# A change to a kernel

A Trainium2 kernel in raw Bass. Each change is traced through the code before it is run; then its result is given, and at the end why.

## The inputs

From the reference program:

~~~python
kernel_name = 'mk_seq_postln_d2_jaxref_r8_0b02cb'
~~~

The reference program's inputs, by name, type and shape:

~~~text
L0_attn_x: float32 [32, 256, 128]
L0_attn_W_in: float32 [256, 128]
L0_attn_conv_w: float32 [128, 4]
L0_attn_conv_b: float32 [128]
L0_attn_W_dt: float32 [128, 128]
L0_attn_b_dt: float32 [128]
L0_attn_A_log: float32 [128, 16]
L0_attn_Bp: float32 [128, 16]
L0_attn_Cp: float32 [128, 16]
L0_attn_Dp: float32 [128]
L0_attn_W_out: float32 [128, 128]
L0_ffn_w1_w: float32 [512, 128]
L0_ffn_w1_s: float32 [512]
L0_ffn_w2_w: float32 [512, 128]
L0_ffn_w2_s: float32 [512]
L0_ffn_h1_w: float32 [512, 512]
L0_ffn_h1_s: float32 [512]
L0_ffn_h2_w: float32 [512, 512]
L0_ffn_h2_s: float32 [512]
L0_ffn_w3_w: float32 [128, 512]
L0_ffn_w3_s: float32 [128]
L1_attn_Wq: float32 [128, 1024]
L1_attn_Wk: float32 [128, 1024]
L1_attn_Wv: float32 [128, 1024]
L1_attn_W_pre_th: float32 [16, 16]
L1_attn_W_post_th: float32 [16, 16]
L1_attn_mem_k: float32 [16, 4, 64]
L1_attn_mem_v: float32 [16, 4, 64]
L1_attn_head_scale_params: float32 [1, 16, 1, 1]
L1_attn_Wg: float32 [128, 1024]
L1_attn_bg: float32 [1024]
L1_attn_Wo: float32 [1024, 128]
L1_ffn_w1_w: float32 [512, 128]
L1_ffn_w1_s: float32 [512]
L1_ffn_w2_w: float32 [512, 128]
L1_ffn_w2_s: float32 [512]
L1_ffn_h1_w: float32 [512, 512]
L1_ffn_h1_s: float32 [512]
L1_ffn_h2_w: float32 [512, 512]
L1_ffn_h2_s: float32 [512]
L1_ffn_w3_w: float32 [128, 512]
L1_ffn_w3_s: float32 [128]
~~~

## The kernel

This version passes the check below. Parts that the changes do not touch are left out, as marked.

~~~python
from contextlib import ExitStack
import numpy as np
import concourse.bass as bass
from concourse import mybir
F32 = mybir.dt.float32
ALU = mybir.AluOpType
ACT = mybir.ActivationFunctionType
AXIS = mybir.AxisListType
P = 128
SEQS, SEQ = 32, 256
STATES, TAPS = 16, 4
HID = 512
HC = HID // P
HEADS, DH, MEM, TOPK = 16, 64, 4, 64
INNER = HEADS * DH
IC = INNER // P
# ... lines 17 to 41 left out
    def sem(self, name):
        return self.ctx.enter_context(self.nc.semaphore(name))
# ... lines 44 to 68 left out
class Norm:
# ... lines 70 to 88 left out
    def act_root(self, act, k):
        k += self.base
        act.wait_ge(self.varied, k + 1)
        act.activation(self.var[:], self.right[:, 0:2], ACT.Identity, bias=self.eps[:]).then_inc(self.lifted, 1)
# ... lines 93 to 110 left out
def scale_hidden(dve, w, rows, scaled):
    for n, k in enumerate(("h1", "h2")):
        by_out = rows[:, 2 + n, :].unsqueeze(1).to_broadcast([P, HC, HID])
        dve.tensor_tensor(w[k][:], w[k][:], by_out, ALU.mult).then_inc(scaled, 1)
class Ffn:
    def __init__(self, room, banks):
        self.banks, self.base = banks, SEQS
        shapes = {"w1": [P, HID], "w2": [P, HID], "h1": [P, HC, HID], "h2": [P, HC, HID], "w3": [P, HID], "s3": [P, 1]}
        self.w = {k: room.sb("w_f1" + k, shape) for k, shape in shapes.items()}
        self.w3c, self.cen3 = room.sb("f1_w3c", [P, HC, P]), room.sb("f1_cen3", [P, P])
# ... lines 121 to 125 left out
    def hidden(self, room):
        self.a, self.b = room.sb("f1_a", [P, HC, SEQ]), room.sb("f1_b", [P, HC, SEQ])
# ... lines 128 to 130 left out
    def pe_fold(self, pe, bank):
        for c in range(HC):
# ... lines 133 to 156 left out
    def pe_hidden(self, pe, layer, m, src, made, ready=None):
        o = self.banks[m // 2]
        for c in range(HC):
            if ready and c % 2 == 0:
                pe.wait_ge(ready[0], ready[1] + c // 2 + 1)
            last = pe.matmul(o[:, (m % 2) * SEQ:(m % 2 + 1) * SEQ], self.w[layer][:, c, m * P:(m + 1) * P], src[:, c, :],
                             start=c == 0, stop=c == HC - 1)
# ... lines 164 to 179 left out
    def pe_w3(self, pe, k):
        k += self.base
        o = self.banks[0]
        for c in range(HC):
# ... lines 184 to 186 left out
class WideNorm:
    def __init__(self, room, sems, name, bank, meanmat, eps):
        self.bank, self.meanmat, self.eps = bank, meanmat, eps
# ... lines 190 to 214 left out
    def act_log(self, act, k):
# ... lines 216 to 218 left out
        act.activation(self.t[:], self.bank[:, SEQ:2 * SEQ], ACT.Ln, bias=self.eps[:]).then_inc(self.root.logged, 1)
# ... lines 220 to 237 left out
class Feed:
    def __init__(self, room, sems, banks):
        self.A, self.B, self.C, self.D, self.E = banks
        shapes = {"w1": [P, HID], "w2": [P, HID], "h1": [P, HC, HID], "h2": [P, HC, HID], "w3": [P, HID], "rows": [P, 4, HID],
                  "s3": [P, 1]}
        self.w = {k: room.sb("w_f0" + k, shape) for k, shape in shapes.items()}
        self.w3c, self.cen3 = room.sb("w3c", [P, HC, P]), room.sb("cen3", [P, P])
        self.a, self.b, self.c = (room.sb(f"f0_{n}", [P, HC, SEQ]) for n in ("a", "b", "c"))
# ... lines 246 to 282 left out
    def pe_hidden(self, pe, layer, m, o, src, made):
        for c in range(HC):
            last = pe.matmul(o[:, (m % 2) * SEQ:(m % 2 + 1) * SEQ], self.w[layer][:, c, m * P:(m + 1) * P], src[:, c, :],
                             start=c == 0, stop=c == HC - 1)
# ... lines 287 to 311 left out
    def pe_w3(self, pe, n, o):
        for c in range(HC):
            if c % 2 == 0:
                pe.wait_ge(self.h2_kept, 2 * n + c // 2 + 1)
            last = pe.matmul(o[:, 0:SEQ], self.w3c[:, c, :], self.c[:, c, :], start=c == 0, stop=c == HC - 1)
# ... lines 317 to 416 left out
        pool.wait_ge(self.k_squared, 4 * b + 2 * t + 2)
        pool.tensor_scalar(self.k_sq[t][:], self.k_sq[t][:], NORM_EPS ** 2, 1.0, ALU.max, ALU.mult).then_inc(self.k_clipped, 1)
    def k_step(self, pool, b, t):
        self.k_root.pool_step(pool, 2 * b + t, self.k_sq[t][:], self.rk[t][:], self.k_t[t][:])
    def first_square(self, act, t, f):
        act.wait_ge(self.k_made, 2 * t + f + 1)
        if t:
            act.wait_ge(self.k_squared, f + 1)
        act.activation(self.sq[:, f, :], self.FRONT[f][:], ACT.Square).then_inc(self.first_squared, 1)
    def first_sum(self, dve, t, f):
        dve.wait_ge(self.first_squared, 2 * t + f + 1)
        dve.tensor_reduce(self.k_sq[t][:, 8 * f:8 * f + 8], self.sq[:, f, :].rearrange("p (h d) -> p h d", d=DH), AXIS.X,
                          ALU.add).then_inc(self.k_squared, 1)
    def first_scale(self, dve, t):
        dve.wait_ge(self.k_root.stepped, Root.STEPS * (t + 1))
        for f in range(2):
            by_head = self.rk[t][:, 8 * f:8 * f + 8].unsqueeze(2).to_broadcast([P, 8, DH])
            dve.tensor_tensor(self.ktok[t][:, f * 512:(f + 1) * 512].rearrange("p (h d) -> p h d", d=DH),
                              self.FRONT[f][:].rearrange("p (h d) -> p h d", d=DH), by_head, ALU.mult).then_inc(self.k_scaled, 1)
    def q_step(self, pool, b):
        self.q_root.pool_step(pool, b, self.q_sq[:], self.rq[:], self.q_t[:])
    def q_clip(self, dve, b):
        dve.wait_ge(self.q_turned, b + 1)
        dve.tensor_scalar(self.q_sq[:], self.Q_TURN[:, 0:2 * HEADS], NORM_EPS ** 2, None, ALU.max).then_inc(self.q_clipped, 1)
class Shared:
    def __init__(self, nc, ctx, d):
        room = self.room = Room(nc, ctx)
        self.d = d
        self.bank = [ctx.enter_context(nc.psum_tensor(f"bank{i}", [P, 512], F32)) for i in range(8)]
        self.x_mid = nc.dram_tensor("x_mid", [P, SEQS * SEQ], F32).ap()
        self.scan_in, self.weights0_in, self.weights1_in = room.sem("scan_in"), room.sem("weights0_in"), room.sem("weights1_in")
        self.ident, self.meanmat = room.sb("w_ident", [P, P]), room.sb("w_meanmat", [P, P])
        self.wq, self.wk, self.wv, self.wg = (room.sb(n, [P, INNER]) for n in ("w_wq", "w_wk", "w_wv", "w_wg"))
        self.wo = room.sb("w_wo", [P, IC, P])
        self.esel, self.stack = room.sb("w_esel", [P, IC, 32]), room.sb("w_stack", [P, HEADS])
        self.cenmat, self.eps = room.sb("w_cenmat", [P, P]), room.sb("eps", [P, 1])
        self.mask = room.sb("w_mask", [P, 3, 2 * QG])
        self.hv = room.sb("w_hv", [P, 2 * IC])
        self.mk = room.sb("w_mk", [HEADS * MEM, 2 * DH])
        bank = self.bank
        self.f1 = Ffn(room, (bank[2], bank[7]))
        self.front = Front(self, room, room, (bank[0], bank[1], bank[5]))
        self.pre, self.post = room.sb("pre", [P, P]), room.sb("post", [P, P])
        self.hh, self.wo_mean, self.mkv = room.sb("hh", [P, 2 * IC]), room.sb("wo_mean", [P, IC]), room.sb("mkv", [KM, 4])
        self.mk_root = Root(room, "mk")
        self.mk_stage, self.memk_ready, self.wo_ready = room.sem("mk_stage"), room.sem("memk_ready"), room.sem("wo_ready")
        self.cleared, self.mixes_in, self.pre_ready = room.sem("cleared"), room.sem("mixes_in"), room.sem("pre_ready")
        self.mid_out = room.sems("mid_out", 2)
        self.mixed_end = [room.sem(f"mixer_{e}_end") for e in ("pe", "act", "dve", "pool")]
    def load_block1(self, queue):
        parts = {"wq": self.wq, "wk": self.wk, "wv": self.wv, "wg": self.wg, "wo": self.wo, "esel": self.esel,
                 "mask": self.mask, "hv": self.hv, "mk": self.mk, "stack": self.stack}
        for name, t in parts.items():
            queue.dma_start(t[:], self.d[name]).then_inc(self.weights1_in, 16)
        self.f1.load(queue, self.d, self.weights1_in)
    WEIGHTS1 = 16 * (10 + Ffn.LOADS + 1)
def mixer_phase(nc, sh, ctx):
    d, bank, ident = sh.d, sh.bank, sh.ident
    sems, room = sh.room, Room(nc, ctx)
    w_in, w_res, w_dt, w_out = (room.sb("w_" + n, [P, P]) for n in ("w_inT", "w_resT", "w_dtT", "w_out"))
    vec, ssm, cenmat, eps = room.sb("w_vec", [P, 7]), room.sb("w_ssm", [P, 3 * STATES]), sh.cenmat, sh.eps
    f1_rows = room.sb("w_f1rows", [P, 4, HID])
    FBANK = bank[0]
    f0 = sh.f0 = Feed(room, sems, bank[3:8])
    f1, front, mkv, mk_root = sh.f1, sh.front, sh.mkv, sh.mk_root
    SCAN0, WEIGHTS0 = 16 * 9, 16 * Feed.LOADS
    conv_b, b_dt, Dp = vec[:, 4:5], vec[:, 5:6], vec[:, 6:7]
    w_outc = room.sb("w_outc", [P, P])
    neg_a, bc = room.sb("neg_a", [P, STATES]), room.sb("bc", [P, STATES])
    NX, ND, NH = 4, 20, 4
    x_in = room.sbs("x_in", [P, SEQ], NX)
    xp, taps = room.sbs("xp", [P, 4 + SEQ], 2), room.sbs("taps", [P, SEQ], 2)
    xc, delta, dx, y = (room.sbs(n, [P, SEQ], 2) for n in ("xc", "delta", "dx", "y"))
    sres = room.sbs("sres", [P, SEQ], 3)
    va, e_, u, err, lu, rl = (room.sb("sp_" + n, [P, SEQ]) for n in ("va", "e", "u", "err", "lu", "rl"))
    dA, hs = room.sbs("dA", [P, SEQ], ND), room.sbs("hs", [P, SEQ], NH)
    z = room.sb("z", [P, SEQ])
    x_a, x_b = room.sbs("x_a", [P, SEQ], 3), room.sbs("x_b", [P, SEQ], 2)
    na = sh.na = WideNorm(room, sems, "na", bank[1], sh.meanmat, eps)
    nb = sh.nb = WideNorm(room, sems, "nb", bank[2], sh.meanmat, eps)
# ... lines 497 to 502 stand in the diff
    absed, rectified, exped, logged = (sems.sem(n) for n in ("absed", "rectified", "sp_exped", "sp_logged"))
    plus_made, erred, parted, dx_made = (sems.sem(n) for n in ("plus_made", "erred", "parted", "dx_made"))
    delta_made, y_begun = sems.sem("delta_made"), sems.sem("y_begun")
    decayed, scanned, summed, z_made = (sems.sem(n) for n in ("decayed", "scanned", "summed", "z_made"))
    PERIODS, FOLD, LATE = SEQS + 5, 4, 13
# ... lines 508 to 514 stand in the diff
    def seq(b):
        return 0 <= b < SEQS
    def sync(sp):
        for name, t in (("w_inT", w_in), ("ident", ident), ("vec", vec), ("ssm", ssm), ("w_resT", w_res), ("w_dtT", w_dt),
                        ("w_out", w_out), ("cenmat", cenmat), ("meanmat", sh.meanmat)):
            sp.dma_start(t[:], d[name]).then_inc(sh.scan_in, 16)
        for p in range(-1, PERIODS):
            for b in ([0, 1] if p == -1 else [p + 2]):
                if not seq(b):
                    continue
                if b >= NX:
                    sp.wait_ge(na.centred, b - NX + 1)
                sp.dma_start(x_in[b % NX][:], d["xT"][:, b * SEQ:(b + 1) * SEQ]).then_inc(x_loaded[b % NX], 16)
                if b == 0:
                    f0.load(sp, d, sh.weights0_in)
            if p == 1:
                sh.load_block1(sp)
                sp.dma_start(f1_rows[:], d["f1rows"]).then_inc(sh.weights1_in, 16)
            if p == 2:
                sp.wait_ge(sh.cleared, 1)
                for q in range(QG):
                    s = slice(q * HEADS, (q + 1) * HEADS)
                    sp.dma_start(sh.pre[s, s], d["preT"]).then_inc(sh.mixes_in, 16)
                    sp.dma_start(sh.post[s, s], d["postT"]).then_inc(sh.mixes_in, 16)
            if p == 8:
                sp.wait_ge(sh.mid_out[0], 16)
                sp.dma_start(front.xb[0][:, MEM:], sh.x_mid[:, 0:SEQ]).then_inc(front.x_loaded[0], 16)
            if seq(p - 5):
                b = p - 5
                sp.wait_ge(nb.normed, b + 1)
                sp.dma_start(sh.x_mid[:, b * SEQ:(b + 1) * SEQ], x_b[b % 2][:]).then_inc(sh.mid_out[b % 2], 16)
    def tensor(pe):
# ... lines 547 to 555 stand in the diff
        pe.wait_ge(out_ready, 1)
        for p in range(PERIODS):
            f, o, n, m, l = p, p - 2, p - 3, p - 4, p - 5
            if p == FOLD:
                pe.wait_ge(const_made, 3)
                for c in range(HC):
                    last = pe.matmul(bank[2][:, c * P:(c + 1) * P], f0.w["w3"][:, c * P:(c + 1) * P], f0.cen3[:], start=True,
                                     stop=True)
# ... lines 564 to 569 stand in the diff
                f0.pe_w1(pe, n, 1, x_a[n % 3][:])
            if p == MEM_KEYS:
                pe.wait_ge(rectified, SEQS)
                pe.wait_ge(sh.mk_stage, 4)
                pe.transpose(bank[0][:, 0:KM], sh.mk[:], ident[0:KM, 0:KM]).then_inc(sh.mk_stage, 1)
            if p == MEM_KEYS + 1:
                pe.wait_ge(sh.memk_ready, 2)
                f1.pe_fold(pe, bank[0])
            if p == KEYS_A:
                pe.wait_ge(f1.folded, 2)
                front.k_piece(pe, 0, 0, 0)
                front.k_piece(pe, 0, 0, 1)
            if p == LAST:
                front.q_piece(pe, 0, 0)
                front.q_piece(pe, 0, 1)
                front.k_turn(pe, 0, 1, 0)
            if seq(l):
                if l == 0:
                    pe.wait_ge(w3_ready, 1)
                if l:
                    pe.wait_ge(nb.normed, l)
                f0.pe_w3(pe, l, nb.bank).then_inc(nb.centred, 1)
            if p == LAST:
                front.k_turn(pe, 0, 1, 1)
            if p == KEYS_B:
                front.k_piece(pe, 0, 1, 0)
                front.k_piece(pe, 0, 1, 1)
            for k in range(HC):
                if seq(m):
# ... lines 599 to 604 stand in the diff
                    f0.pe_w2(pe, n, 0, x_a[n % 3][:])
                    f0.pe_w2(pe, n, 1, x_a[n % 3][:])
                if k == OUT_A and seq(o):
                    pe.wait_ge(z_made, o + 1)
                    if o:
                        pe.wait_ge(na.normed, o)
                    pe.matmul(na.bank[:, 0:SEQ], w_outc[:], z[:], start=True, stop=False)
# ... lines 612 to 620 stand in the diff
                if n == 0 and k == 0:
                    pe.wait_ge(f0.scaled, 4)
                if seq(n):
                    f0.pe_h1(pe, n, k)
        for c2 in range(2, IC // 2):
            front.q_sum(pe, 0, c2 - 2)
            front.q_piece(pe, 0, c2)
        front.q_sum(pe, 0, IC // 2 - 2)
        front.q_sum(pe, 0, IC // 2 - 1)
        front.q_turn(pe, 0)
        pe.wait_ge(nb.normed, SEQS)
        pe.sem_inc(sh.mixed_end[0], 1)
    def scalar(act):
        act.wait_ge(sh.scan_in, SCAN0)
        act.preload_act_table_set(EXP_LN)
        act.activation(neg_a[:], ssm[:, 0:STATES], ACT.Exp).then_inc(a_made, 1)
        act.wait_ge(const_made, 1)
        act.wait_ge(eps_set, 1)
        def decay(b, s):
            j = b * STATES + s
            if s == 0:
                act.wait_ge(delta_made, b + 1)
            if j >= ND:
                act.wait_ge(scanned, j - ND + 1)
            act.activation(dA[j % ND][:], delta[b % 2][:], ACT.Exp, scale=neg_a[:, s:s + 1]).then_inc(decayed, 1)
        def spread(g):
            act.wait_ge(projected, g + 1)
            if g >= 2:
                act.wait_ge(tapped, (TAPS - 1) * (g - 1))
            act.activation(xp[g % 2][:, 4:], FBANK[:, 0:SEQ], ACT.Copy)
            act.activation(taps[g % 2][:], FBANK[:, 0:SEQ], ACT.Copy, scale=vec[:, TAPS - 1:TAPS]).then_inc(conved, 1)
        spread(0)
        for p in range(PERIODS):
            f, s_, o, n, m, l = p, p - 1, p - 2, p - 3, p - 4, p - 5
            if seq(f) or seq(n):
                act.preload_act_table_set(SILU)
            if seq(f):
                act.wait_ge(tapped, (TAPS - 1) * (f + 1))
                if f >= 2:
                    act.wait_ge(dx_made, f - 1)
# ... lines 661 to 666 stand in the diff
                f0.act_silu(act, n, 1)
            act.preload_act_table_set(EXP_LN)
            if p == LAST:
                for c2 in range(2):
                    front.q_keep(act, 0, c2)
                front.k_keep(act, 0, 1, 0)
            if p == LAST:
                front.k_keep(act, 0, 1, 1)
            if p == MEM_SUM:
                act.wait_ge(sh.weights1_in, sh.WEIGHTS1)
                act.activation(front.sq[0:KM, 0, 0:DH], sh.mk[:, 0:DH], ACT.Square).then_inc(sh.mk_stage, 1)
            if p == MEM_SUM + 2:
                act.wait_ge(sh.mk_stage, 3)
                mk_root.act_guess(act, 0, mkv[:, 1:2], mkv[:, 3:4], mkv[:, 2:3])
            if p == MEM_KEYS + 1:
                act.wait_ge(f1.folded, 1)
                act.activation(f1.w3c[:].rearrange("p c n -> p (c n)"), bank[0][:], ACT.Copy).then_inc(f1.folded, 1)
            for s in range(STATES):
                if seq(s_):
                    decay(s_, s)
                if s == SPREAD and seq(p + 1):
# ... lines 688 to 697 stand in the diff
                        act.wait_ge(erred, f)
                    act.activation(e_[:], va[:], ACT.Exp, scale=-1.0).then_inc(exped, 1)
                if s == BEGIN and seq(f):
                    act.wait_ge(xc_made, f + 1)
                    if f >= 2:
                        act.wait_ge(z_made, f - 1)
                    act.activation(y[f % 2][:], xc[f % 2][:], ACT.Copy, scale=Dp).then_inc(y_begun, 1)
                if s == SQUARE_B and seq(l):
                    nb.act_square_added(act, l)
                if s == LOG_B and seq(l):
                    nb.act_log(act, l)
                if s == LOG_B + 1 and seq(l):
                    nb.act_guess(act, l)
                if s == LOG_B + 2 and seq(l):
                    nb.act_guess2(act, l)
                if s == SQUARE_A and seq(o):
                    na.act_square(act, o)
                if s == LOG_SP and seq(f):
                    act.wait_ge(plus_made, f + 1)
                    act.activation(lu[:], u[:], ACT.Ln).then_inc(logged, 1)
                if s == LOG_A and seq(o):
                    na.act_log(act, o)
                if s == LOG_A + 1 and seq(o):
                    na.act_guess(act, o)
                if s == LOG_A + 2 and seq(o):
                    na.act_guess2(act, o)
            if p == KEYS_A:
                for f in range(2):
                    front.first_square(act, 0, f)
                front.k_guess(act, 0, 0)
            if p == KEYS_B:
                for f in range(2):
                    front.first_square(act, 1, f)
                front.k_guess(act, 0, 1)
                for f in range(2):
                    front.k_keep(act, 0, 0, f)
            if seq(m):
                act.preload_act_table_set(GELU)
                f0.act_h2(act, m, 0, nb.centred)
                f0.act_h2(act, m, 1, nb.centred)
            if seq(n):
                if not seq(m):
                    act.preload_act_table_set(GELU)
                f0.act_h1(act, n, 0)
                f0.act_h1(act, n, 1)
        for c2 in range(2, IC // 2):
            front.q_keep(act, 0, c2)
        front.qn_keep(act, 0)
        front.q_guess(act, 0)
        act.wait_ge(nb.normed, SEQS)
        act.sem_inc(sh.mixed_end[1], 1)
    def vector(dve):
        dve.wait_ge(sh.scan_in, SCAN0)
        dve.wait_ge(a_made, 1)
        dve.tensor_scalar(neg_a[:], neg_a[:], -1.0, None, ALU.mult).then_inc(const_made, 1)
        dve.tensor_tensor(bc[:], ssm[:, STATES:2 * STATES], ssm[:, 2 * STATES:3 * STATES], ALU.mult).then_inc(const_made, 1)
        dve.wait_ge(out_folded, 1)
        dve.tensor_copy(w_outc[:], bank[1][:, 0:P]).then_inc(out_ready, 1)
        dve.wait_ge(const_made, 2)
        def tap(g, k):
            if k == 0:
                dve.wait_ge(conved, g + 1)
                if g < 2:
                    dve.wait_ge(padded, 1)
            else:
                dve.wait_ge(tapped, (TAPS - 1) * g + k)
            dve.scalar_tensor_tensor(out=taps[g % 2][:], in0=xp[g % 2][:, 1 + k:1 + k + SEQ], scalar=vec[:, k:k + 1],
                                     in1=taps[g % 2][:], op0=ALU.mult, op1=ALU.add).then_inc(tapped, 1)
        def scan(b, s):
            j = b * STATES + s
            if s == 0:
                dve.wait_ge(dx_made, b + 1)
            dve.wait_ge(decayed, j + 1)
            if j >= NH:
                dve.wait_ge(summed, j - NH + 1)
            dve.tensor_tensor_scan(hs[j % NH][:], dA[j % ND][:], dx[b % 2][:], 0.0, ALU.mult, ALU.add).then_inc(scanned, 1)
        def add_up(b, s):
            j = b * STATES + s
            dve.wait_ge(scanned, j + 1)
            if s == 0:
# ... lines 778 to 815 left out
        for p in range(PERIODS):
# ... lines 817 to 825 left out
            for t in range(STATES):
# ... lines 827 to 865 left out
                if t == PLUS + 2 and seq(f):
                    dve.wait_ge(erred, f + 1)
                    dve.wait_ge(rectified, f + 1)
                    dve.tensor_tensor(err[:], rl[:], err[:], ALU.subtract).then_inc(parted, 1)
# ... lines 870 to 893 left out
                if t == DELTA + 1 and seq(f):
# ... lines 895 to 898 left out
                    dve.tensor_tensor(dx[f % 2][:], delta[f % 2][:], xc[f % 2][:], ALU.mult).then_inc(dx_made, 1)
                for k in range(TAPS - 1):
                    if t == TAP_AT[k] and seq(p + 1):
# ... lines 902 to 930 left out
def attention_phase(nc, sh, ctx, out):
    d, bank, front = sh.d, sh.bank, sh.front
    sems, room = sh.room, Room(nc, ctx)
# ... lines 934 to 1096 left out
    def seq(b):
        return 0 <= b < SEQS
# ... lines 1099 to 1158 left out
    def tensor(pe):
# ... lines 1160 to 1264 left out
        for p in range(-1, PERIODS):
            for t in range(BEATS):
# ... lines 1267 to 1298 left out
                for m in range(HC):
# ... lines 1300 to 1323 left out
    def scalar(act):
# ... lines 1325 to 1343 left out
        def exps(b, i, pair):
# ... lines 1345 to 1353 left out
            for j in (2 * pair, 2 * pair + 1):
                one = scores(b, QUAD[i][j])
                act.activation(one, one, ACT.Exp, bias=peak[k % 2][:, j:j + 1], accum_out=total[k % 4][:, j:j + 1]).then_inc(e_made, 1)
# ... lines 1357 to 1403 left out
        def g_keep(b, c2):
            act.wait_ge(g_made, IC // 2 * b + c2 + 1)
            for c in range(2):
                cc = 2 * c2 + c
                last = act.activation(gate[:, cc, :], FRONT[c2 % 2][:, c * SEQ:(c + 1) * SEQ], ACT.Tanh,
                                      bias=hh[:, IC + cc:IC + cc + 1], scale=0.5)
# ... lines 1410 to 1757 left out
def lay_out(i):
# ... lines 1759 to 1761 left out
    w_in = np.asarray(i["L0_attn_W_in"])
    a["w_inT"], a["w_resT"] = as_is(w_in[:P].T), as_is(w_in[P:].T)
# ... lines 1764 to 1768 left out
    for b in (0, 1):
        f = lambda n: np.asarray(i[f"L{b}_ffn_{n}"])
        a[f"f{b}w1"], a[f"f{b}w2"] = as_is(f("w1_w").T), as_is(f("w2_w").T)
        for n in ("h1", "h2"):
            a[f"f{b}{n}"] = as_is(f(n + "_w").T.reshape(HC, P, HID).transpose(1, 0, 2))
# ... lines 1774 to 1813 left out
~~~

## The check

Each version is built for the chip and then run in the instruction-level simulator with its race detector on. The run must end, and the outputs must be finite and agree with the reference within bounds. A version can fail by a data race, a semaphore race, a deadlock, NaN or inf, wrong values, a read of memory that it has not written, or a refusal by the build. The simulator fills memory that was never written with NaN and refuses most reads of bytes that still belong to an earlier tile.

## Change 1, to the kernel above

~~~diff
--- before.py
+++ after.py
@@ -497,6 +497,7 @@
     nb.cen, nb.added = room.sb("nb_cen", [P, SEQ]), sems.sem("nb_added")
     x_loaded = sems.sems("x_loaded", NX)
     eps_set, padded, projected, tapped = (sems.sem(n) for n in ("eps_set", "padded", "projected", "tapped"))
+    res_made = sems.sem("res_made")
     out_folded, out_ready, w3_folded, w3_ready = (sems.sem(n) for n in ("out_folded", "out_ready", "w3_folded", "w3_ready"))
     a_made, const_made = sems.sem("a_made"), sems.sem("const_made")
     conved, xc_made, sres_made, dt_made = (sems.sem(n) for n in ("conved", "xc_made", "sres_made", "dt_made"))
@@ -508,7 +509,7 @@
     ABS, BEGIN, LOG_B, SQUARE_A, LOG_SP, LOG_A = 7, 8, 1, 6, 9, 9
     Z, PLUS, MISS_B, GATE, MISS_A, DELTA = 1, 7, 2, 1, 10, 12
     VAR_B, DT, W2, OUT_A, VAR_A = 0, 0, 0, 2, 0
-    PROJECT, SPREAD, TAP_AT = 1, 12, (13, 14, 15)
+    PROJECT, SPREAD, TAP_AT = 1, 5, (6, 7, 8)
     MEM_SUM, MEM_KEYS, KEYS_A, KEYS_B, LAST = 10, SEQS, SEQS + 2, SEQS + 3, SEQS + 4
     SUMS, SCALE_A, SCALE_B = 4, 7, 12
     ADD_B, SQUARE_B = 0, 0
@@ -547,9 +548,8 @@
         def project(g):
             pe.wait_ge(x_loaded[g % NX], 16 * (g // NX + 1))
             if g:
-                pe.wait_ge(rectified, g)
-            pe.matmul(FBANK[:, 0:SEQ], w_in[:], x_in[g % NX][:], start=True, stop=True)
-            pe.matmul(FBANK[:, SEQ:2 * SEQ], w_res[:], x_in[g % NX][:], start=True, stop=True).then_inc(projected, 1)
+                pe.wait_ge(conved, g)
+            pe.matmul(FBANK[:, 0:SEQ], w_in[:], x_in[g % NX][:], start=True, stop=True).then_inc(projected, 1)
         pe.wait_ge(sh.scan_in, SCAN0)
         project(0)
         pe.matmul(bank[1][:, 0:P], w_out[:], cenmat[:], start=True, stop=True).then_inc(out_folded, 1)
@@ -564,6 +564,10 @@
                 last.then_inc(w3_folded, 1)
             if n == 0:
                 pe.wait_ge(f0.scaled, 2)
+            if seq(f):
+                if f:
+                    pe.wait_ge(rectified, f)
+                pe.matmul(FBANK[:, SEQ:2 * SEQ], w_res[:], x_in[f % NX][:], start=True, stop=True).then_inc(res_made, 1)
             if seq(n):
                 pe.wait_ge(na.normed, n + 1)
                 f0.pe_w1(pe, n, 0, x_a[n % 3][:])
@@ -599,6 +603,8 @@
                     f0.pe_h2(pe, m, k)
                 if p == KEYS_B and k >= 2:
                     front.k_turn(pe, 0, 0, k - 2)
+                if k == PROJECT and seq(p + 1):
+                    project(p + 1)
                 if k == VAR_B and seq(l):
                     nb.pe_var(pe, l)
                 if k == W2 and seq(n):
@@ -612,9 +618,9 @@
                     pe.matmul(na.bank[:, 0:SEQ], cenmat[:], x_in[o % NX][:], start=False, stop=True).then_inc(na.centred, 1)
                 if k == DT and seq(f):
                     pe.wait_ge(sres_made, f + 1)
-                    pe.matmul(FBANK[:, 0:SEQ], w_dt[:], xc[f % 2][:], start=True, stop=True).then_inc(dt_made, 1)
+                    pe.matmul(FBANK[:, SEQ:2 * SEQ], w_dt[:], xc[f % 2][:], start=True, stop=True).then_inc(dt_made, 1)
             for k in range(HC):
-                if k == PROJECT and seq(p + 1):
+                if k == PROJECT - HC and seq(p + 1):
                     project(p + 1)
                 if k == VAR_A and seq(o):
                     na.pe_var(pe, o)
@@ -661,6 +667,7 @@
                 if f >= 3:
                     act.wait_ge(z_made, f - 2)
                 act.activation(xc[f % 2][:], taps[f % 2][:], ACT.Silu, bias=conv_b).then_inc(xc_made, 1)
+                act.wait_ge(res_made, f + 1)
                 act.activation(sres[f % 3][:], FBANK[:, SEQ:2 * SEQ], ACT.Silu).then_inc(sres_made, 1)
             if seq(n):
                 f0.act_silu(act, n, 0)
@@ -688,10 +695,10 @@
                     spread(p + 1)
                 if s == ABS and seq(f):
                     act.wait_ge(dt_made, f + 1)
-                    act.activation(va[:], FBANK[:, 0:SEQ], ACT.Abs, bias=b_dt).then_inc(absed, 1)
+                    act.activation(va[:], FBANK[:, SEQ:2 * SEQ], ACT.Abs, bias=b_dt).then_inc(absed, 1)
                     if f:
                         act.wait_ge(delta_made, f)
-                    act.activation(rl[:], FBANK[:, 0:SEQ], ACT.Relu, bias=b_dt).then_inc(rectified, 1)
+                    act.activation(rl[:], FBANK[:, SEQ:2 * SEQ], ACT.Relu, bias=b_dt).then_inc(rectified, 1)
                 if s == ABS + 1 and seq(f):
                     act.wait_ge(absed, f + 1)
                     if f:
~~~

### Trace

1. The hunks, in the diff's order.
 - Line 497: a new semaphore `res_made`.
 - Line 508: `SPREAD` goes from 12 to 5, and `TAP_AT` from (13, 14, 15) to (6, 7, 8).
 - Line 547: `project(g)` waits `conved >= g` instead of `rectified >= g` and writes only `FBANK[:, 0:SEQ]`.
 - Line 564: the `w_res` matmul moves to the start of period f and writes `FBANK[:, SEQ:2*SEQ]`. It waits `rectified >= f` only if f is nonzero, and raises `res_made`.
 - Line 599: `project(p + 1)` runs at k == 1 of the first k loop.
 - Line 612: the `w_dt` matmul targets the second half, and the old project call becomes `k == PROJECT - HC`.
 - Line 661: ACT waits `res_made >= f + 1` before `sres`.
 - Line 688: Abs and Relu read the second half.
 `FBANK` is `bank[0]`, 512 fp32, which is one 2 KiB bank over all 128 partitions. Both halves lie in it.

2. The names. `res_made` is created before use, incremented once per f by PE, and awaited once per f by ACT at f + 1. Increments come from one matmul stream, so no two producers mix. `PROJECT - HC` is 1 - 4 = -3, never equal to k in 0..3, so the second call is dead and project(p + 1) runs once per period. Counts: project(0) gives `projected` 1, and period p gives p + 2. `spread(p + 1)` waits p + 2, which agrees.

3. Does PE overwrite the first half too early? Project(p + 1) in period p waits `conved >= p + 1`. That increment sits on spread(p)'s second activation, after its Copy into `xp`. ACT is strict FIFO, so both reads of the first half are finished. The dt result has left that half, so `rectified` is not needed for those bytes.

4. Does project(p + 1) collide with ACT reads of the second half? In steady state, p = 10, PE issues DT(10) at k = 0 behind `sres_made >= 11`, then project(11) at k = 1. ACT's last reads of the bank were spread(10), Abs(9), Relu(9) and sres(10), all finished. Abs(10) comes at s = 7, after spread(11) at s = 5, and spread waits `projected >= 12`. ACT therefore cannot reach Abs(10) until project(11) has completed. The source order at `s == SPREAD` before `s == ABS` closes this one.

5. Res(p) for p >= 1. `rectified >= p` follows Relu(p - 1), which follows spread(p) on the same ACT queue (s = 5 of period p - 1). For p = 1, `rectified >= 1` covers spread(1), Abs(0) and Relu(0). For p = 31 it covers spread(31), Abs(30) and Relu(30). Every ACT access of bank 0 is finished when res(p) writes.

6. Res(0), the first trip. The guard is `if f:`, so no wait belongs to it. PE order is: project(0) raises `projected` to 1; the `w_out` matmul into bank 1 raises `out_folded`; `pe.wait_ge(out_ready, 1)`; then at p = 0 (FOLD and n == 0 do not apply) res(0) writes `FBANK[:, 256:512]`. ACT runs `spread(0)` before its period loop: it waits `projected >= 1` and performs two activations that read `FBANK[:, 0:256]`. Is res(0) ordered after these reads? `out_ready` comes from DVE's copy of bank 1, which waits on `scan_in`, `a_made` and `out_folded`. None of these follows spread(0): `a_made` is raised before it, and `conved` is not awaited by PE until project(1), which is after res(0). In the other direction, spread(0) waits only `projected`, `const_made` and `eps_set`, none raised by res(0). The two are unordered.

7. Does the difference of columns save it? The Trainium skill's PSUM page states that TensorE writing while ScalarE reads in one bank and 32-partition quadrant raises a collision, also at disjoint columns, and that semaphores must guard by bank and quadrant. Both accesses cover all four quadrants of bank 0. The code before the change kept this rule: both project matmuls preceded the single `projected`, and DT waited `sres_made`, although `xc_made` would have sufficed for its operand.

8. Overlap in time is plausible too. Once project(0) completes, ACT runs two 256-column activations, each about 186 ns + 0.833 × 256, roughly 400 ns, so about 800 ns. In that span PE needs only a 128-column matmul, a short DVE copy and the semaphore trip before res(0). ACT could be late through `eps_set`, whose producer is left out, but no order follows from that.

9. Deadlock through the earlier spread? ACT at s = 5 of period p waits project(p + 1), which needs DT(p) (sres(p), at the start of ACT's period), h2(m, 0..1), W2 and pe_var(l), the last fed by the square at s = 0. x_in[p + 1] was requested in sync's period p - 1 and needs `na.centred >= p - 2`, reached by OUT_A in period p - 1. OUT_A's `z_made` wait comes at k = 2, after project. At p = 3 and 4, PE waits `f0.scaled` and `const_made` before res, but ACT's silu of w1 at the start of the same periods already sat behind those waits. No cycle appears in the printed lines; DVE's lines 817 to 865 are left out.

10. Buffers of the moved work. `spread(g)` reuses `taps[g % 2]` and `xp[g % 2]` after `tapped >= 3 * (g - 1)`, which covers all taps of g - 2. The Silu that read `taps` of g - 2 precedes spread(g - 1), whose `conved` project(g) awaits before it raises the `projected` that spread(g) waits for. The taps at t = 6, 7, 8 wait `conved` from s = 5, and xc(p + 1) waits `tapped >= 3 * (p + 2)`. `x_in[f % 4]` is read by res(f) on PE before the centring matmul of o = f, and its completion gates reuse. Nothing here is early.

11. Bits: every FBANK matmul has `start=True` and `stop=True`, so clearing the bank's written bits harms no open sum.

12. Weighing: the later trips are ordered, and values and semaphore counts hold. The unguarded first `w_res` matmul against spread(0) in bank 0 remains. It is met at the very start, before any output. The forecast is a data race in the form of a PSUM bank conflict; the doubt is whether the check treats disjoint halves of one bank as conflicting.

Verdict before the run: it fails with a data race (chance of passing: 27 in 100).

### Result

The version failed with a data race.

~~~text
PsumBankConflict: PSUM bank conflict (core 0): PE WRITE(bank0) and the earlier Activation READ(bank0) both use PSUM bank 0, partitions 0-31, and nothing orders them: the earlier instruction is Activation instruction #3 and engine PE is only synchronized with Activation instructions through #1.
Prior Instruction I-2400 : ACT Activation out=[dt.float32@taps0_set:[[256, 128], [1, 256]]] in=[dt.float32@bank0_set:[[512, 128], [1, 256]], 0, dt.float32@w_vec_set+3:[[7, 128], [1, 1]], 0] func=ActivationFunctionType.Copy  update:S[conved]++1
Current Instruction I-54 :  PE Matmult wait:S[out_ready]>=1 out=[dt.float32@bank0_set+256:[[512, 128], [1, 256]]] in=[dt.float32@x_in0_set:[[256, 128], [1, 256]], dt.float32@w_w_resT_set:[[128, 128], [1, 128]]] start_tensor_calc=True stop_tensor_calc=True tile_size=(128, 128) tile_position=(0, 0)  update:S[res_made]++1
~~~

## Trying a fix

Step 6 found this. The message's PE Matmult waiting `out_ready` >= 1 is the first `w_res` product. Activation instruction #3, which updates `conved`, is `spread(0)`'s second copy. PE is synchronized only through #1, the `Exp` behind `a_made`. The repair must supply `conved` >= 1 when f is 0.

~~~diff
--- before.py
+++ after.py
@@ -568,4 +568,6 @@
                 if f:
                     pe.wait_ge(rectified, f)
+                else:
+                    pe.wait_ge(conved, 1)
                 pe.matmul(FBANK[:, SEQ:2 * SEQ], w_res[:], x_in[f % NX][:], start=True, stop=True).then_inc(res_made, 1)
             if seq(n):
~~~

`conved` reaches 1 on the second read of `spread(0)`, so the first `w_res` write follows both reads in bank 0. That spread needs only `projected` >= 1, `const_made` and `eps_set`, so no cycle appears. The next `conved` increment needs `project(1)`, issued after the new wait. Later trips keep `rectified`. The remaining doubt is a fault hidden behind this early stop, likely in the earlier taps or left-out vector lines. Chance of passing: 83 in 100.

The patched version passed the check.

The run confirms that `pe.wait_ge(conved, 1)` closes the conflict and that nothing else fails the check; the patched version was not run on a chip. It cures the fault, and gives up only the overlap of the first `w_res` product with `spread(0)`. The new order also covers the `conved` wait in `project(1)`. The forecast's "needs only `projected` >= 1, `const_made` and `eps_set`" omits `scan_in`, which `scalar` waits first. No other printed place needs mending.

## Why change 1 failed

The rule that decides is in the PSUM page of the Trainium skill: accesses by different engines are guarded by bank and quadrant, disjoint columns included. Before the change the `w_res` matmul stood inside `project` and carried the `projected` increment, so `spread(0)` could not start before it ended.

On a chip, an overlap of a TensorE write and a ScalarE read raises `PSUM_COLLISION` and mostly gives wrong read data; how often they would overlap is not run.

The trace in hindsight. The forecast of the trace was right. Step 6 decided it, and step 7 supplied the bank rule.

Step 8 is false in "each about 186 ns + 0.833 × 256". The taps activation takes `scale=vec[:, TAPS - 1:TAPS]`, a pointer operand, so it costs about 280 + 213 = 493 ns against 399 ns for the Copy. With the 93 ns overlap the pair still takes about 800 ns.

Step 6 is false in "waits only `projected`, `const_made` and `eps_set`": `scalar` also waits `scan_in` first, which gives no order here.

The first result settles step 12's doubt: disjoint halves of one bank do conflict. Step 9 rested partly on left-out lines, as it said; the patched version ran to its end, so no deadlock showed.

To carry over. When a matmul is moved out of the group whose semaphore increment released another engine's reads, check the first trip for every wait under a guard such as `if f:`, and look for an order against every other engine's accesses to the same PSUM bank and quadrant, not only the same columns.
